# A change to a kernel

A Trainium2 kernel in raw Bass. Each change is traced through the code before it is run; then its result is given, and at the end why.

## The inputs

From the reference program:

~~~python
kernel_name = 'mk_dlrm_tower_d1_rec_r8_d3adf9'
~~~

The reference program's inputs, by name, type and shape:

~~~text
dense_ctx: float32 [1024, 16]
ids: int32 [1024, 39]
tbl_0: float32 [12500, 16]
tbl_1: float32 [125000, 16]
tbl_2: float32 [1250, 16]
tbl_3: float32 [1000, 16]
tbl_4: float32 [1250, 16]
tbl_5: float32 [1250, 16]
tbl_6: float32 [1000, 16]
tbl_7: float32 [1000, 16]
tbl_8: float32 [125000, 16]
tbl_9: float32 [12500, 16]
tbl_10: float32 [1250, 16]
tbl_11: float32 [1250, 16]
tbl_12: float32 [1000, 16]
tbl_13: float32 [12500, 16]
tbl_14: float32 [125000, 16]
tbl_15: float32 [125000, 16]
tbl_16: float32 [12500, 16]
tbl_17: float32 [125000, 16]
tbl_18: float32 [12500, 16]
tbl_19: float32 [1250, 16]
tbl_20: float32 [1250, 16]
tbl_21: float32 [1250, 16]
tbl_22: float32 [1000, 16]
tbl_23: float32 [12500, 16]
tbl_24: float32 [1000, 16]
tbl_25: float32 [125000, 16]
tbl_26: float32 [1250, 16]
tbl_27: float32 [1250, 16]
tbl_28: float32 [12500, 16]
tbl_29: float32 [12500, 16]
tbl_30: float32 [125000, 16]
tbl_31: float32 [1250, 16]
tbl_32: float32 [125000, 16]
tbl_33: float32 [12500, 16]
tbl_34: float32 [125000, 16]
tbl_35: float32 [12500, 16]
tbl_36: float32 [1000, 16]
tbl_37: float32 [125000, 16]
tbl_38: float32 [12500, 16]
W_top1: float32 [272, 512]
b_top1: float32 [512]
W_top2: float32 [512, 256]
b_top2: float32 [256]
W_top3: float32 [256, 1]
L0_rec_W0: float32 [1521, 128]
L0_rec_W1: float32 [4992, 128]
~~~

## The kernel

This version passes the check below.

~~~python
from contextlib import ExitStack
import numpy as np
import concourse.bass as bass
import concourse.mybir as mybir
FIELDS, DIM, BATCH, OUT = 39, 16, 1024, 128
TILE = 128
TILES, PAIRS = BATCH // TILE, BATCH // TILE // 2
CHUNKS = 4
COLS = TILE * DIM // CHUNKS
OFFSETS = list(range(1, 20)) + [0]
SLOTS = [3] * 6 + [2]
STEPS = len(SLOTS)
ROWS = [s * FIELDS for s in SLOTS]
STACK = 3 * FIELDS
GROUP = 128 // DIM
GROUPS = 4
PART = 32
EXT = FIELDS + 1
PAIR = 2 * TILE
CTX, H1, H2 = 16, 512, 256
Z_RING = 4
SUM_AT = [(n // 24, n // 6 % 4, n % 6) for n in range(6, 30)]
TOP_AT = [(1, 1, 2), (1, 1, 4), (1, 2, 2), (1, 2, 4), (1, 3, 2), (1, 3, 3), (1, 3, 4)]
SPLIT_AT = [(2, 2), (2, 4), (2, 6), (3, 0)]
def build(nc, dense_t, ids, tables, w0_mn, w0_nm, w1, wt1, bt1, wt2, bt2, wt3,
          pick, ident, mask, out):
    f32, f32r, bf16, i32 = mybir.dt.float32, mybir.dt.float32r, mybir.dt.bfloat16, mybir.dt.int32
    ALU, ACT = mybir.AluOpType, mybir.ActivationFunctionType
    with ExitStack() as ctx:
        def sbuf(name, shape, dt=f32):
            return ctx.enter_context(nc.sbuf_tensor(name, shape, dt))
        def sem(name):
            return ctx.enter_context(nc.semaphore(name))
        w0_sb = sbuf("w0_sb", [STACK, STEPS, OUT])
        w0_other = sbuf("w0_other", [STACK, STEPS, OUT])
        w0_hi = sbuf("w0_hi", [STACK, STEPS, OUT], f32r)
        w0_lo = sbuf("w0_lo", [STACK, STEPS, OUT], f32r)
        w1_sb = sbuf("w1_sb", [OUT, FIELDS, OUT])
        wt1_sb = sbuf("wt1_sb", [128, 2, H1])
        wt1_ctx = sbuf("wt1_ctx", [CTX, H1])
        wt2_sb = sbuf("wt2_sb", [128, H1 // 128, H2])
        wt3_sb = sbuf("wt3_sb", [128, H2 // 128])
        bt1_sb = sbuf("bt1_sb", [128, H1 // 128])
        bt2_sb = sbuf("bt2_sb", [128, H2 // 128])
        pick_in_sb = sbuf("pick_in_sb", [STACK, len(OFFSETS) * FIELDS + STACK])
        pick_all = sbuf("pick_all", [STACK, len(OFFSETS) * FIELDS + STACK], bf16)
        pick_sb = pick_all[:, 0:len(OFFSETS) * FIELDS]
        copies_sb = pick_all[:, len(OFFSETS) * FIELDS:]
        ident_sb = sbuf("ident_sb", [128, 128])
        ident_bf = sbuf("ident_bf", [128, 128], bf16)
        mask_sb = sbuf("mask_sb", [128, GROUP])
        ids_sb = sbuf("ids_sb", [TILE, TILES, FIELDS], i32)
        ids_now = sbuf("ids_now", [TILE, 2, FIELDS], i32)
        rows_sb = sbuf("rows_sb", [TILE, 2, FIELDS * DIM])
        parts_sb = sbuf("parts_sb", [TILE, DIM, STACK], bf16)
        rest_sb = sbuf("rest_sb", [TILE, DIM, FIELDS])
        gate_sb = sbuf("gate_sb", [1, 2])
        xt_sb = sbuf("xt_sb", [STACK, 2, TILE, DIM], bf16)
        a_sb = sbuf("a_sb", [STACK, 2, COLS])
        z_sb = sbuf("z_sb", [STACK, Z_RING, COLS])
        z_hi = sbuf("z_hi", [STACK, Z_RING, COLS], f32r)
        z_lo = sbuf("z_lo", [STACK, Z_RING, COLS], f32r)
        x1t_sb = sbuf("x1t_sb", [OUT, COLS])
        x1g_sb = sbuf("x1g_sb", [128, GROUPS, OUT])
        xd_sb = sbuf("xd_sb", [128, 2, GROUPS, GROUP, EXT])
        g_sb = sbuf("g_sb", [OUT, 2, EXT, PAIR])
        z2_sb = sbuf("z2_sb", [OUT, PAIR])
        ctx_sb = sbuf("ctx_sb", [CTX, PAIR])
        h1_sb = sbuf("h1_sb", [128, H1 // 128, PAIR])
        h2_sb = sbuf("h2_sb", [128, H2 // 128, PAIR])
        y_sb = sbuf("y_sb", [1, PAIRS, PAIR])
        ring = [ctx.enter_context(nc.psum_tensor(f"ring{k}", [128, COLS], f32)) for k in range(3)]
        acc = [ctx.enter_context(nc.psum_tensor(f"acc{k}", [128, COLS], f32)) for k in range(2)]
        turn = ctx.enter_context(nc.psum_tensor("turn", [128, COLS], f32))
        g_ps = ctx.enter_context(nc.psum_tensor("g_ps", [128, COLS], f32))
        top_ps = ctx.enter_context(nc.psum_tensor("top_ps", [128, COLS], f32))
        turn_bf = turn[:, :].bitcast(bf16)
        ids_in = sem("ids_in")
        pick_in = sem("pick_in")
        pick_ready = sem("pick_ready")
        w0_in = sem("w0_in")
        mask_in = sem("mask_in")
        top_in = sem("top_in")
        bias_in = sem("bias_in")
        ctx_in = sem("ctx_in")
        ident_bf_ready = sem("ident_bf_ready")
        w0_folded = sem("w0_folded")
        mask_set = sem("mask_set")
        ids_copied = sem("ids_copied")
        gate_passed = sem("gate_passed")
        gathered = [sem("gathered_even"), sem("gathered_odd")]
        split_step = sem("split_step")
        xt_turned = sem("xt_turned")
        xt_ready = sem("xt_ready")
        a_picked = sem("a_picked")
        a_ready = sem("a_ready")
        b_picked = sem("b_picked")
        z_ready = sem("z_ready")
        zh_ready = sem("zh_ready")
        zl_ready = sem("zl_ready")
        w0_done = sem("w0_done")
        x1t_ready = sem("x1t_ready")
        x1_turned = sem("x1_turned")
        x1g_ready = sem("x1g_ready")
        xg_picked = sem("xg_picked")
        xd_ready = sem("xd_ready")
        g_done = sem("g_done")
        g_ready = sem("g_ready")
        top_done = sem("top_done")
        top_ready = sem("top_ready")
        stored = sem("stored")
        def wait(engine, semaphore, value):
            if isinstance(value, int) and value <= 0:
                return
            engine.wait_ge(semaphore, value)
        def by_pairs(engine, pair):
            pair(0, True, False)
            with engine.Fori(1, PAIRS - 1) as i:
                pair(i, False, False)
            pair(PAIRS - 1, False, True)
        block = ctx.enter_context(nc.Block())
        @block.sync
        def _(sp):
            full = STEPS - 1
            sp.dma_start(ids_sb[:, :, :], ids.rearrange("(t p) f -> p t f", p=TILE)).then_inc(ids_in, 16)
            sp.dma_start(ident_sb[:, :], ident).then_inc(mask_in, 16)
            sp.dma_start(mask_sb[:, :], mask).then_inc(mask_in, 16)
            sp.dma_start(pick_in_sb[:, :], pick).then_inc(pick_in, 16)
            for weights, dst in ((w0_mn, w0_sb), (w0_nm, w0_other)):
                sp.dma_start(dst[:, 0:full, :],
                             weights[0:full * STACK, :].rearrange("(t p) o -> p t o", p=STACK)).then_inc(w0_in, 16)
                left = weights.shape[0] - full * STACK
                sp.dma_start(dst[0:left, full, :], weights[full * STACK:, :]).then_inc(w0_in, 16)
            sp.dma_start(w1_sb[:, :, :], w1.rearrange("(m n) o -> n m o", n=OUT)).then_inc(top_in, 16)
            sp.dma_start(wt1_sb[:, :, :], wt1[0:2 * OUT, :].rearrange("(c p) h -> p c h", p=128)).then_inc(top_in, 16)
            sp.dma_start(wt1_ctx[:, :], wt1[2 * OUT:, :]).then_inc(top_in, 16)
            sp.dma_start(wt2_sb[:, :, :], wt2.rearrange("(c p) h -> p c h", p=128)).then_inc(top_in, 16)
            sp.dma_start(wt3_sb[:, :], wt3).then_inc(top_in, 16)
            sp.dma_start(bt1_sb[:, :], bt1).then_inc(bias_in, 16)
            sp.dma_start(bt2_sb[:, :], bt2).then_inc(bias_in, 16)
            def pair(j):
                wait(sp, top_done, 8 * j - 3)
                sp.dma_start(ctx_sb[:, :], dense_t[:, bass.ds(j * PAIR, PAIR)]).then_inc(ctx_in, 16)
            pair(0)
            with sp.Fori(1, PAIRS) as j:
                pair(j)
            sp.wait_ge(top_ready, 8 * PAIRS + 1)
            sp.dma_start(out, y_sb[:, :, :].rearrange("p j b -> p (j b)")).then_inc(stored, 16)
            sp.wait_ge(stored, 16)
        @block.gpsimd
        def _(pool):
            nc.gpsimd.memset(gate_sb[:, :], 0.0).then_inc(gate_passed, 1)
            pool.wait_ge(ids_in, 16)
            def pair(i, first, last):
                for u in range(2):
                    t = 2 * i + u
                    wait(pool, gathered[u], 16 * FIELDS * i)
                    nc.gpsimd.tensor_copy(ids_now[:, u, :], ids_sb[:, bass.ds(t, 1), :].rearrange(
                        "p t f -> p (t f)")).then_inc(ids_copied, 1)
                    pool.wait_ge(gate_passed, t + 1)
                    wait(pool, split_step, 4 * (t - 2) + 2)
                    pool.wait_ge(ids_copied, t + 1)
                    nc.gpsimd.tensor_tensor(gate_sb[:, 1:2], gate_sb[:, 0:1], gate_sb[:, 0:1],
                                            ALU.add).then_inc(gate_passed, 1)
                    for f in range(FIELDS):
                        nc.gpsimd.indirect_dma_start(
                            rows_sb[:, u, f * DIM:(f + 1) * DIM], None, tables[f],
                            bass.IndirectOffsetOnAxis(ap=ids_now[:, u, f:f + 1], axis=0)).then_inc(gathered[u], 16)
            by_pairs(pool, pair)
        @block.vector
        def _(dve):
            full = STEPS - 1
            dve.wait_ge(w0_in, 64)
            nc.vector.tensor_tensor(w0_sb[:, 0:full, :], w0_sb[:, 0:full, :], w0_other[:, 0:full, :],
                                    ALU.add).then_inc(w0_folded, 1)
            nc.vector.tensor_tensor(w0_sb[0:FIELDS, full, :], w0_sb[0:FIELDS, full, :],
                                    w0_other[0:FIELDS, full, :], ALU.add).then_inc(w0_folded, 1)
            dve.wait_ge(w0_folded, 2)
            nc.vector.tensor_copy(w0_hi[:, 0:full, :], w0_sb[:, 0:full, :]).then_inc(w0_folded, 1)
            nc.vector.tensor_copy(w0_hi[0:ROWS[full], full, :], w0_sb[0:ROWS[full], full, :]).then_inc(w0_folded, 1)
            dve.wait_ge(w0_folded, 4)
            nc.vector.tensor_tensor(w0_lo[:, 0:full, :], w0_sb[:, 0:full, :], w0_hi[:, 0:full, :].bitcast(f32),
                                    ALU.subtract).then_inc(w0_folded, 1)
            nc.vector.tensor_tensor(w0_lo[0:ROWS[full], full, :], w0_sb[0:ROWS[full], full, :],
                                    w0_hi[0:ROWS[full], full, :].bitcast(f32), ALU.subtract).then_inc(w0_folded, 1)
            dve.wait_ge(mask_in, 32)
            nc.vector.tensor_copy(ident_bf[:, :], ident_sb[:, :]).then_inc(ident_bf_ready, 1)
            dve.wait_ge(pick_in, 16)
            nc.vector.tensor_copy(pick_all[:, :], pick_in_sb[:, :]).then_inc(pick_ready, 1)
            for half in range(2):
                for g in range(GROUPS):
                    nc.vector.tensor_copy(xd_sb[:, half, g, :, FIELDS], mask_sb[:, :]).then_inc(mask_set, 1)
            def split(t, u, step):
                rows = rows_sb[:, u, :].rearrange("p (m d) -> p d m", d=DIM)
                part = [parts_sb[:, :, k * FIELDS:(k + 1) * FIELDS] for k in range(3)]
                if step == 0:
                    dve.wait_ge(gathered[u], 8 * FIELDS * (t - u + 2))
                    wait(dve, xt_turned, 2 * t)
                    nc.vector.tensor_copy(part[0], rows).then_inc(split_step, 1)
                    return
                dve.wait_ge(split_step, 4 * t + step)
                if step == 1:
                    nc.vector.tensor_tensor(rest_sb[:, :, :], rows, part[0], ALU.subtract).then_inc(split_step, 1)
                elif step == 2:
                    nc.vector.tensor_copy(part[1], rest_sb[:, :, :]).then_inc(split_step, 1)
                else:
                    nc.vector.tensor_tensor(part[2], rest_sb[:, :, :], part[1], ALU.subtract).then_inc(split_step, 1)
            def product(c, q, s):
                rows, slot = ROWS[s], (q * STEPS + s) % Z_RING
                if s == 0:
                    dve.wait_ge(a_ready, c + 1)
                dve.wait_ge(b_picked, STEPS * c + s + 1)
                wait(dve, zl_ready, STEPS * c + s - Z_RING + 1)
                where = ring[(0, 1, 2, 0, 1, 0, 1)[s]]
                nc.vector.tensor_tensor(z_sb[0:rows, slot, :], where[0:rows, :], a_sb[0:rows, q % 2, :],
                                        ALU.mult).then_inc(z_ready, 1)
            def rest(c, q, s):
                rows, slot = ROWS[s], (q * STEPS + s) % Z_RING
                dve.wait_ge(zh_ready, STEPS * c + s + 1)
                wait(dve, w0_done, STEPS * c + s - Z_RING + 1)
                nc.vector.tensor_tensor(z_lo[0:rows, slot, :], z_sb[0:rows, slot, :],
                                        z_hi[0:rows, slot, :].bitcast(f32), ALU.subtract).then_inc(zl_ready, 1)
            def diagonal(c, q, half):
                if half == 0:
                    dve.wait_ge(xg_picked, c + 1)
                    wait(dve, g_done, GROUPS * (c - 1))
                g0, shape = 2 * half, [128, 2, GROUP, FIELDS]
                x = ring[2][:, g0 * FIELDS:(g0 + 2) * FIELDS].rearrange("p (g m) -> p g m", g=2)
                nc.vector.tensor_tensor(
                    xd_sb[:, q % 2, g0:g0 + 2, :, 0:FIELDS], x.unsqueeze(2).to_broadcast(shape),
                    mask_sb[:, :].unsqueeze(1).unsqueeze(3).to_broadcast(shape), ALU.mult).then_inc(xd_ready, 1)
            def chunk(t, u, q, first_tile, last_tile, carried):
                c = CHUNKS * t + q
                for s in range(STEPS):
                    product(c, q, s)
                    if s >= 2:
                        rest(c, q, s - 2)
                    elif carried:
                        rest(c - 1, (q - 1) % CHUNKS, s + 5)
                    if q < 3 and s == 6:
                        diagonal(c, q, 0)
                    if s == 0 and q > 0:
                        diagonal(c - 1, q - 1, 1)
                    if q == 3 and s in (3, 4):
                        diagonal(c, q, s - 3)
                    if (q, s) in SPLIT_AT and not (first_tile or last_tile):
                        split(t + 1, 1 - u, SPLIT_AT.index((q, s)))
            def pair(i, first, last):
                for u in range(2):
                    for q in range(CHUNKS):
                        chunk(2 * i + u, u, q, first and u == 0, last and u == 1, not (first and q == 0))
                    if first and u == 0:
                        for s in (5, 6):
                            rest(3, 3, s)
                        for step in range(4):
                            split(1, 1, step)
            for step in range(4):
                split(0, 0, step)
            by_pairs(dve, pair)
            for s in (5, 6):
                rest(CHUNKS * TILES - 1, 3, s)
        @block.scalar
        def _(act):
            act.wait_ge(bias_in, 32)
            nc.scalar.copy(y_sb[:, 0, 0:1], bt1_sb[0:1, 0:1]).then_inc(top_ready, 1)
            def keep_xt(t, u, half):
                act.wait_ge(xt_turned, 2 * t + half + 1)
                if half == 0:
                    wait(act, xg_picked, CHUNKS * (t - 1))
                nc.scalar.copy(xt_sb[:, u, :, 8 * half:8 * half + 8],
                               turn_bf[0:STACK, :].rearrange("k (d b) -> k b d", d=8)).then_inc(xt_ready, 1)
            def keep_a(c, q):
                act.wait_ge(a_picked, c + 1)
                wait(act, z_ready, STEPS * (c - 1))
                nc.scalar.copy(a_sb[:, q % 2, :], ring[2][0:STACK, :]).then_inc(a_ready, 1)
            def keep_zh(c, q, s):
                rows, slot = ROWS[s], (q * STEPS + s) % Z_RING
                act.wait_ge(z_ready, STEPS * c + s + 1)
                wait(act, w0_done, STEPS * c + s - Z_RING + 1)
                nc.scalar.copy(z_hi[0:rows, slot, :], z_sb[0:rows, slot, :]).then_inc(zh_ready, 1)
            def keep_x1t(c, q):
                act.wait_ge(w0_done, STEPS * (c + 1))
                wait(act, x1_turned, c)
                nc.scalar.copy(x1t_sb[:, :], acc[q % 2][:, :]).then_inc(x1t_ready, 1)
            def keep_x1g(c):
                act.wait_ge(x1_turned, c + 1)
                wait(act, g_done, GROUPS * c)
                nc.scalar.copy(x1g_sb[:, :, :], turn[:, :].rearrange("p (g n) -> p g n", g=GROUPS)
                               ).then_inc(x1g_ready, 1)
            def keep_g(i, u, q, g):
                act.wait_ge(g_done, GROUPS * (CHUNKS * (2 * i + u) + q) + g + 1)
                b0 = u * TILE + (q * GROUPS + g) * GROUP
                nc.scalar.copy(g_sb[:, bass.ds(i % 2, 1), :, b0:b0 + GROUP].rearrange("n s m b -> n (s b) m"),
                               g_ps[:, 0:GROUP * EXT].rearrange("n (b m) -> n b m", m=EXT)).then_inc(g_ready, 1)
            def keep_top(j, k):
                act.wait_ge(top_done, 8 * j + k + 1)
                if k == 0:
                    nc.scalar.copy(z2_sb[:, :], top_ps[:, 0:PAIR]).then_inc(top_ready, 1)
                elif k < 5:
                    nc.scalar.activation(h1_sb[:, k - 1, :], top_ps[:, 0:PAIR], ACT.Relu,
                                         bias=bt1_sb[:, k - 1:k]).then_inc(top_ready, 1)
                elif k < 7:
                    nc.scalar.activation(h2_sb[:, k - 5, :], top_ps[:, 0:PAIR], ACT.Relu,
                                         bias=bt2_sb[:, k - 5:k - 4]).then_inc(top_ready, 1)
                else:
                    nc.scalar.copy(y_sb[:, bass.ds(j, 1), :].rearrange("p j b -> p (j b)"),
                                   top_ps[0:1, 0:PAIR]).then_inc(top_ready, 1)
            def place(i, u, q, back):
                n = CHUNKS * u + q - back
                return (i if n >= 0 else i - 1), n // CHUNKS % 2, n % CHUNKS
            def chunk(i, u, q, first, last):
                t = 2 * i + u
                c = CHUNKS * t + q
                first_tile, last_tile = first and u == 0, last and u == 1
                turns_xt = q == 3 and not (first_tile or last_tile)
                has_before = not (first_tile and q == 0)
                carried = not (first and q == 0)
                tower = {s: TOP_AT.index((u, q, s)) + 1 for s in range(STEPS) if (u, q, s) in TOP_AT and not first}
                keep_zh(c, q, 0)
                if carried and not (first_tile and q == 1):
                    keep_g(*place(i, u, q, 2), 3)
                keep_zh(c, q, 1)
                if carried:
                    keep_x1t(c - 1, (q - 1) % CHUNKS)
                keep_zh(c, q, 2)
                if has_before:
                    keep_x1g(c - 1)
                if (u, q) == (1, 1) and not first:
                    keep_top(i - 1, 0)
                keep_zh(c, q, 3)
                if turns_xt:
                    keep_xt(t + 1, 1 - u, 0)
                if q < 3:
                    keep_a(c + 1, q + 1)
                keep_zh(c, q, 4)
                if has_before:
                    keep_g(*place(i, u, q, 1), 0)
                if turns_xt:
                    keep_xt(t + 1, 1 - u, 1)
                if 2 in tower:
                    keep_top(i - 1, tower[2])
                keep_zh(c, q, 5)
                if has_before:
                    keep_g(*place(i, u, q, 1), 1)
                if 3 in tower:
                    keep_top(i - 1, tower[3])
                keep_zh(c, q, 6)
                if turns_xt:
                    keep_a(c + 1, 0)
                if has_before:
                    keep_g(*place(i, u, q, 1), 2)
                if 4 in tower:
                    keep_top(i - 1, tower[4])
            def finish_chunk(i, u, q):
                c = CHUNKS * (2 * i + u) + q
                keep_g(*place(i, u, q, 1), 3)
                keep_x1t(c, q)
            def pair(i, first, last):
                for u in range(2):
                    for q in range(CHUNKS):
                        chunk(i, u, q, first, last)
                    if first and u == 0:
                        finish_chunk(0, 0, 3)
                        keep_xt(1, 1, 0)
                        keep_xt(1, 1, 1)
                        keep_a(CHUNKS, 0)
            keep_xt(0, 0, 0)
            keep_xt(0, 0, 1)
            keep_a(0, 0)
            by_pairs(act, pair)
            finish_chunk(PAIRS - 1, 1, 3)
            keep_x1g(CHUNKS * TILES - 1)
            for g in range(GROUPS):
                keep_g(PAIRS - 1, 1, 3, g)
            for k in range(8):
                keep_top(PAIRS - 1, k)
        @block.tensor
        def _(pe):
            def turn_xt(t, half):
                if half == 0:
                    pe.wait_ge(split_step, 4 * t + 4)
                    wait(pe, x1g_ready, 4 * t - 1)
                else:
                    pe.wait_ge(xt_ready, 2 * t + 1)
                for d in range(8):
                    last = nc.tensor.transpose(turn_bf[0:STACK, d * TILE:(d + 1) * TILE],
                                               parts_sb[:, 8 * half + d, :], ident_bf[:, :])
                last.then_inc(xt_turned, 1)
            def chunk_of_x(u, q):
                return xt_sb[:, u, PART * q:PART * (q + 1), :].rearrange("k b d -> k (b d)")
            def pick_a(u, q):
                nc.tensor.matmul(ring[2][0:STACK, :], copies_sb, chunk_of_x(u, q),
                                 start=True, stop=True).then_inc(a_picked, 1)
            def pick_b(u, q, s):
                k0 = sum(ROWS[:s])
                nc.tensor.matmul(ring[(0, 1, 2, 0, 1, 0, 1)[s]][0:ROWS[s], :], pick_sb[:, k0:k0 + ROWS[s]],
                                 chunk_of_x(u, q), start=True, stop=True).then_inc(b_picked, 1)
            def weigh(c, q, s):
                pe.wait_ge(zl_ready, STEPS * c + s + 1)
                if s == 0:
                    wait(pe, x1t_ready, c - 1)
                rows, slot = ROWS[s], (q * STEPS + s) % Z_RING
                terms = [(w0_lo, z_hi), (w0_hi, z_hi), (w0_hi, z_lo)]
                for n, (w, z) in enumerate(terms):
                    last = nc.tensor.matmul(acc[q % 2][:, :], w[0:rows, s, :], z[0:rows, slot, :],
                                            start=(s == 0 and n == 0), stop=(s == STEPS - 1 and n == 2))
                last.then_inc(w0_done, 1)
            def pick_x(u, q):
                for g in range(GROUPS):
                    b0 = (q * GROUPS + g) * GROUP
                    last = nc.tensor.matmul(ring[2][:, g * FIELDS:(g + 1) * FIELDS],
                                            xt_sb[:, u, b0:b0 + GROUP, :].rearrange("k b d -> k (b d)"),
                                            pick_sb[:, (len(OFFSETS) - 1) * FIELDS:], start=True, stop=True)
                last.then_inc(xg_picked, 1)
            def turn_x1(c, q, xt_halves):
                pe.wait_ge(x1t_ready, c + 1)
                if q == 3:
                    wait(pe, xt_ready, xt_halves)
                else:
                    wait(pe, x1g_ready, c)
                for g in range(GROUPS):
                    last = nc.tensor.transpose(turn[:, g * OUT:(g + 1) * OUT],
                                               x1t_sb[:, g * 128:(g + 1) * 128], ident_sb[:, :])
                last.then_inc(x1_turned, 1)
            def g_group(c, q, g):
                if g == 0:
                    pe.wait_ge(x1g_ready, c + 1)
                if g % 2 == 0:
                    pe.wait_ge(xd_ready, 2 * c + g // 2 + 1)
                wait(pe, g_ready, GROUPS * c + g)
                nc.tensor.matmul(g_ps[:, 0:GROUP * EXT], x1g_sb[:, g, :],
                                 xd_sb[:, q % 2, g, :, :].rearrange("p b m -> p (b m)"),
                                 start=True, stop=True).then_inc(g_done, 1)
            def sum_x2(j, m0, m1):
                if m0 == 0:
                    pe.wait_ge(top_ready, 8 * j + 1)
                    pe.wait_ge(g_ready, 8 * GROUPS * (j + 1))
                for m in range(m0, m1):
                    last = nc.tensor.matmul(top_ps[:, 0:PAIR], w1_sb[:, m, :], g_of(j, m),
                                            start=(m == 0), stop=(m == FIELDS - 1))
                if m1 == FIELDS:
                    last.then_inc(top_done, 1)
            def g_of(j, m):
                return g_sb[:, bass.ds(j % 2, 1), m, :].rearrange("n s b -> n (s b)")
            def top(j, k):
                pe.wait_ge(top_ready, 8 * j + k + 1)
                dst = top_ps[:, 0:PAIR]
                if k < 5:
                    if k == 1:
                        pe.wait_ge(ctx_in, 16 * (j + 1))
                    h = slice((k - 1) * 128, k * 128)
                    terms = [(wt1_sb[:, 0, h], g_of(j, FIELDS)), (wt1_sb[:, 1, h], z2_sb[:, :]), (wt1_ctx[:, h], ctx_sb[:, :])]
                elif k < 7:
                    h = slice((k - 5) * 128, (k - 4) * 128)
                    terms = [(wt2_sb[:, n, h], h1_sb[:, n, :]) for n in range(H1 // 128)]
                else:
                    dst = top_ps[0:1, 0:PAIR]
                    terms = [(wt3_sb[:, n:n + 1], h2_sb[:, n, :]) for n in range(H2 // 128)]
                for n, (w, x) in enumerate(terms):
                    last = nc.tensor.matmul(dst, w, x, start=(n == 0), stop=(n == len(terms) - 1))
                last.then_inc(top_done, 1)
            def chunk(i, u, q, first, last):
                t = 2 * i + u
                c = CHUNKS * t + q
                first_tile, last_tile = first and u == 0, last and u == 1
                nxt_u, nxt_q = (u, q + 1) if q < 3 else (1 - u, 0)
                alone = q == 3 and (first_tile or last_tile)
                has_before = not (first_tile and q == 0)
                def side(s):
                    if has_before and s == 0:
                        turn_x1(c - 1, (q - 1) % 4, 2 * t + 2)
                    if has_before and s >= 2 and s < 6:
                        g_group(c - 1, (q - 1) % 4, s - 2)
                    if q == 3 and not alone and s in (1, 2):
                        turn_xt(t + 1, s - 1)
                    if (u, q, s) in SUM_AT and not first:
                        n = SUM_AT.index((u, q, s))
                        sum_x2(i - 1, n * FIELDS // len(SUM_AT), (n + 1) * FIELDS // len(SUM_AT))
                    if (u, q, s) in TOP_AT and not first:
                        top(i - 1, TOP_AT.index((u, q, s)) + 1)
                for s in range(STEPS):
                    if s == 0:
                        pe.wait_ge(z_ready, STEPS * c + 1)
                        pick_b(u, q, 3)
                    elif s == 1:
                        pe.wait_ge(z_ready, STEPS * c + 2)
                        pick_b(u, q, 4)
                    elif s == 2:
                        pe.wait_ge(z_ready, STEPS * c + 3)
                        if q < 3:
                            pick_a(u, q + 1)
                        else:
                            pick_x(u, q)
                        pe.wait_ge(z_ready, STEPS * c + 4)
                        pick_b(u, q, 5)
                    elif s == 3:
                        pe.wait_ge(z_ready, STEPS * c + 5)
                        pick_b(u, q, 6)
                    elif s == 4 and not alone:
                        if q < 3:
                            pe.wait_ge(a_ready, c + 2)
                            pick_x(u, q)
                        else:
                            pe.wait_ge(xd_ready, 2 * (c + 1))
                            pe.wait_ge(xt_ready, 2 * t + 4)
                            pick_a(nxt_u, nxt_q)
                        pe.wait_ge(z_ready, STEPS * c + 6)
                        pick_b(nxt_u, nxt_q, 0)
                    elif s == 5 and not alone:
                        pe.wait_ge(z_ready, STEPS * c + 7)
                        pick_b(nxt_u, nxt_q, 1)
                    elif s == 6 and not alone:
                        if q < 3:
                            pe.wait_ge(xd_ready, 2 * (c + 1))
                        else:
                            pe.wait_ge(a_ready, c + 2)
                        pick_b(nxt_u, nxt_q, 2)
                    if s:
                        side(s - 1)
                    weigh(c, q, s)
                side(STEPS - 1)
            def begin(t, u):
                pe.wait_ge(xt_ready, 2 * t + 2)
                wait(pe, xd_ready, 2 * CHUNKS * t)
                pick_a(u, 0)
                wait(pe, z_ready, STEPS * CHUNKS * t)
                pick_b(u, 0, 0)
                pick_b(u, 0, 1)
                pe.wait_ge(a_ready, CHUNKS * t + 1)
                pick_b(u, 0, 2)
            def pair(i, first, last):
                for u in range(2):
                    for q in range(CHUNKS):
                        chunk(i, u, q, first, last)
                    if first and u == 0:
                        turn_xt(1, 0)
                        turn_xt(1, 1)
                        begin(1, 1)
            pe.wait_ge(ident_bf_ready, 1)
            turn_xt(0, 0)
            turn_xt(0, 1)
            pe.wait_ge(pick_ready, 1)
            pe.wait_ge(w0_folded, 6)
            pe.wait_ge(mask_set, 2 * GROUPS)
            pe.wait_ge(top_in, 80)
            begin(0, 0)
            by_pairs(pe, pair)
            turn_x1(CHUNKS * TILES - 1, 3, 0)
            for g in range(GROUPS):
                g_group(CHUNKS * TILES - 1, 3, g)
            sum_x2(PAIRS - 1, 0, FIELDS)
            for k in range(1, 8):
                top(PAIRS - 1, k)
def _constants():
    pick = np.zeros((3, FIELDS, len(OFFSETS), FIELDS), np.float32)
    for n, k in enumerate(OFFSETS):
        for m in range(FIELDS):
            pick[:, (m + k) % FIELDS, n, m] = 1
    copies = np.zeros((3, FIELDS, 3, FIELDS), np.float32)
    for m in range(FIELDS):
        copies[:, m, :, m] = 1
    mask = np.zeros((GROUP, DIM, GROUP), np.float32)
    for b in range(GROUP):
        mask[b, :, b] = 1
    return {"pick": np.concatenate([pick.reshape(STACK, -1), copies.reshape(STACK, -1)], 1),
            "ident": np.eye(128, dtype=np.float32), "mask": mask.reshape(128, GROUP)}
def kernel(**inputs):
    import concourse.bacc as _bacc
    from concourse.bass_utils import run_bass_kernel_spmd as _run
    nc = _bacc.Bacc("TRN2", target_bir_lowering=False, num_devices=1)
    w0 = np.asarray(inputs["L0_rec_W0"]).reshape(FIELDS, FIELDS, OUT)
    m = np.arange(FIELDS)
    arrays = {
        "in_dense_t": np.ascontiguousarray(np.asarray(inputs["dense_ctx"]).T),
        "in_ids": np.asarray(inputs["ids"]),
        "in_w0_mn": np.concatenate([w0[m, (m + k) % FIELDS] for k in OFFSETS]),
        "in_w0_nm": np.concatenate([w0[(m + k) % FIELDS, m] for k in OFFSETS if k]),
        "in_w1": np.asarray(inputs["L0_rec_W1"]),
        "in_wt1": np.asarray(inputs["W_top1"]), "in_bt1": np.asarray(inputs["b_top1"]).reshape(-1, 128).T,
        "in_wt2": np.asarray(inputs["W_top2"]), "in_bt2": np.asarray(inputs["b_top2"]).reshape(-1, 128).T,
        "in_wt3": np.asarray(inputs["W_top3"]).reshape(-1, 128).T,
    }
    arrays.update({f"in_{n}": a for n, a in _constants().items()})
    arrays.update({f"in_tbl_{f}": np.asarray(inputs[f"tbl_{f}"]) for f in range(FIELDS)})
    arrays = {n: np.ascontiguousarray(a) for n, a in arrays.items()}
    ap = {n[3:]: nc.dram_tensor(n, a.shape, mybir.dt.from_np(a.dtype), kind="ExternalInput").ap()
          for n, a in arrays.items()}
    out = nc.dram_tensor("out_y", (1, BATCH), mybir.dt.float32, kind="ExternalOutput").ap()
    build(nc, ap["dense_t"], ap["ids"], [ap[f"tbl_{f}"] for f in range(FIELDS)], ap["w0_mn"], ap["w0_nm"],
          ap["w1"], ap["wt1"], ap["bt1"], ap["wt2"], ap["bt2"], ap["wt3"],
          ap["pick"], ap["ident"], ap["mask"], out)
    r = _run(nc, [arrays], core_ids=[0])
    return np.asarray(r.results[0]["out_y"]).reshape(BATCH, 1)
~~~

## The check

Each version is built for the chip and then run in the instruction-level simulator with its race detector on. The run must end, and the outputs must be finite and agree with the reference within bounds. A version can fail by a data race, a semaphore race, a deadlock, NaN or inf, wrong values, a read of memory that it has not written, or a refusal by the build. The simulator fills memory that was never written with NaN and refuses most reads of bytes that still belong to an earlier tile.

## Change 1, to the kernel above

~~~diff
--- before.py
+++ after.py
@@ -19,9 +19,10 @@
 PAIR = 2 * TILE
 CTX, H1, H2 = 16, 512, 256
 Z_RING = 4
-SUM_AT = [(n // 24, n // 6 % 4, n % 6) for n in range(6, 30)]
-TOP_AT = [(1, 1, 2), (1, 1, 4), (1, 2, 2), (1, 2, 4), (1, 3, 2), (1, 3, 3), (1, 3, 4)]
-SPLIT_AT = [(2, 2), (2, 4), (2, 6), (3, 0)]
+SUM_AT = [(n // 24, n // 6 % 4, n % 6) for n in range(6, 33)]
+TOP_AT = [(1, 1, 4), (1, 2, 1), (1, 2, 3), (1, 2, 4), (1, 3, 1), (1, 3, 3), (1, 3, 4)]
+SPLIT_AT = [[(2, 4), (2, 6), (3, 0), (3, 0)], [(2, 3), (2, 4), (2, 5), (2, 5)], [(1, 2), (1, 4), (1, 6), (2, 0)]]
+TURN_AT = [[(3, 1), (3, 2)], [(2, 5), (2, 6)], [(2, 1), (2, 2)]]
 def build(nc, dense_t, ids, tables, w0_mn, w0_nm, w1, wt1, bt1, wt2, bt2, wt3,
           pick, ident, mask, out):
     f32, f32r, bf16, i32 = mybir.dt.float32, mybir.dt.float32r, mybir.dt.bfloat16, mybir.dt.int32
@@ -113,6 +114,10 @@
             if isinstance(value, int) and value <= 0:
                 return
             engine.wait_ge(semaphore, value)
+        def kind(first, u):
+            return u if first else 2
+        def late_a(first, u, q):
+            return first and u == 0 and q == 3
         def by_pairs(engine, pair):
             pair(0, True, False)
             with engine.Fori(1, PAIRS - 1) as i:
@@ -229,7 +234,7 @@
                 nc.vector.tensor_tensor(
                     xd_sb[:, q % 2, g0:g0 + 2, :, 0:FIELDS], x.unsqueeze(2).to_broadcast(shape),
                     mask_sb[:, :].unsqueeze(1).unsqueeze(3).to_broadcast(shape), ALU.mult).then_inc(xd_ready, 1)
-            def chunk(t, u, q, first_tile, last_tile, carried):
+            def chunk(t, u, q, first, last_tile, carried):
                 c = CHUNKS * t + q
                 for s in range(STEPS):
                     product(c, q, s)
@@ -237,26 +242,24 @@
                         rest(c, q, s - 2)
                     elif carried:
                         rest(c - 1, (q - 1) % CHUNKS, s + 5)
-                    if q < 3 and s == 6:
+                    if late_a(first, u, q):
+                        if s in (4, 5):
+                            diagonal(c, q, s - 4)
+                    elif s == 6:
                         diagonal(c, q, 0)
-                    if s == 0 and q > 0:
-                        diagonal(c - 1, q - 1, 1)
-                    if q == 3 and s in (3, 4):
-                        diagonal(c, q, s - 3)
-                    if (q, s) in SPLIT_AT and not (first_tile or last_tile):
-                        split(t + 1, 1 - u, SPLIT_AT.index((q, s)))
+                    if s == 0 and carried and not late_a(first, 1 - u, (q - 1) % CHUNKS):
+                        diagonal(c - 1, (q - 1) % CHUNKS, 1)
+                    for step in range(4):
+                        if SPLIT_AT[kind(first, u)][step] == (q, s) and not last_tile:
+                            split(t + 1, 1 - u, step)
             def pair(i, first, last):
                 for u in range(2):
                     for q in range(CHUNKS):
-                        chunk(2 * i + u, u, q, first and u == 0, last and u == 1, not (first and q == 0))
-                    if first and u == 0:
-                        for s in (5, 6):
-                            rest(3, 3, s)
-                        for step in range(4):
-                            split(1, 1, step)
+                        chunk(2 * i + u, u, q, first, last and u == 1, not (first and (u, q) == (0, 0)))
             for step in range(4):
                 split(0, 0, step)
             by_pairs(dve, pair)
+            diagonal(CHUNKS * TILES - 1, 3, 1)
             for s in (5, 6):
                 rest(CHUNKS * TILES - 1, 3, s)
         @block.scalar
@@ -311,46 +314,45 @@
             def chunk(i, u, q, first, last):
                 t = 2 * i + u
                 c = CHUNKS * t + q
-                first_tile, last_tile = first and u == 0, last and u == 1
-                turns_xt = q == 3 and not (first_tile or last_tile)
-                has_before = not (first_tile and q == 0)
-                carried = not (first and q == 0)
-                tower = {s: TOP_AT.index((u, q, s)) + 1 for s in range(STEPS) if (u, q, s) in TOP_AT and not first}
+                last_tile = last and u == 1
+                has_before = not (first and (u, q) == (0, 0))
+                has_two_before = has_before and not (first and (u, q) == (0, 1))
+                with_a = not (last_tile and q == 3)
+                def behind(s):
+                    if (q, s) in TURN_AT[kind(first, u)] and not last_tile:
+                        keep_xt(t + 1, 1 - u, TURN_AT[kind(first, u)].index((q, s)))
+                    if (u, q, s) in TOP_AT and not first:
+                        keep_top(i - 1, TOP_AT.index((u, q, s)) + 1)
                 keep_zh(c, q, 0)
-                if carried and not (first_tile and q == 1):
+                if has_two_before:
                     keep_g(*place(i, u, q, 2), 3)
                 keep_zh(c, q, 1)
-                if carried:
+                if has_before:
                     keep_x1t(c - 1, (q - 1) % CHUNKS)
                 keep_zh(c, q, 2)
                 if has_before:
                     keep_x1g(c - 1)
-                if (u, q) == (1, 1) and not first:
-                    keep_top(i - 1, 0)
                 keep_zh(c, q, 3)
-                if turns_xt:
-                    keep_xt(t + 1, 1 - u, 0)
-                if q < 3:
-                    keep_a(c + 1, q + 1)
+                behind(1)
+                if with_a and not late_a(first, u, q):
+                    keep_a(c + 1, (q + 1) % CHUNKS)
                 keep_zh(c, q, 4)
                 if has_before:
                     keep_g(*place(i, u, q, 1), 0)
-                if turns_xt:
-                    keep_xt(t + 1, 1 - u, 1)
-                if 2 in tower:
-                    keep_top(i - 1, tower[2])
+                behind(2)
+                if (u, q) == (1, 1) and not first:
+                    keep_top(i - 1, 0)
                 keep_zh(c, q, 5)
                 if has_before:
                     keep_g(*place(i, u, q, 1), 1)
-                if 3 in tower:
-                    keep_top(i - 1, tower[3])
+                behind(3)
                 keep_zh(c, q, 6)
-                if turns_xt:
+                if late_a(first, u, q):
                     keep_a(c + 1, 0)
                 if has_before:
                     keep_g(*place(i, u, q, 1), 2)
-                if 4 in tower:
-                    keep_top(i - 1, tower[4])
+                for s in (4, 5, 6):
+                    behind(s)
             def finish_chunk(i, u, q):
                 c = CHUNKS * (2 * i + u) + q
                 keep_g(*place(i, u, q, 1), 3)
@@ -359,11 +361,6 @@
                 for u in range(2):
                     for q in range(CHUNKS):
                         chunk(i, u, q, first, last)
-                    if first and u == 0:
-                        finish_chunk(0, 0, 3)
-                        keep_xt(1, 1, 0)
-                        keep_xt(1, 1, 1)
-                        keep_a(CHUNKS, 0)
             keep_xt(0, 0, 0)
             keep_xt(0, 0, 1)
             keep_a(0, 0)
@@ -376,10 +373,10 @@
                 keep_top(PAIRS - 1, k)
         @block.tensor
         def _(pe):
-            def turn_xt(t, half):
+            def turn_xt(t, half, c):
                 if half == 0:
                     pe.wait_ge(split_step, 4 * t + 4)
-                    wait(pe, x1g_ready, 4 * t - 1)
+                    wait(pe, x1g_ready, c)
                 else:
                     pe.wait_ge(xt_ready, 2 * t + 1)
                 for d in range(8):
@@ -412,10 +409,10 @@
                                             xt_sb[:, u, b0:b0 + GROUP, :].rearrange("k b d -> k (b d)"),
                                             pick_sb[:, (len(OFFSETS) - 1) * FIELDS:], start=True, stop=True)
                 last.then_inc(xg_picked, 1)
-            def turn_x1(c, q, xt_halves):
+            def turn_x1(c, xt_halves):
                 pe.wait_ge(x1t_ready, c + 1)
-                if q == 3:
-                    wait(pe, xt_ready, xt_halves)
+                if xt_halves is not None:
+                    pe.wait_ge(xt_ready, xt_halves)
                 else:
                     wait(pe, x1g_ready, c)
                 for g in range(GROUPS):
@@ -462,22 +459,30 @@
             def chunk(i, u, q, first, last):
                 t = 2 * i + u
                 c = CHUNKS * t + q
-                first_tile, last_tile = first and u == 0, last and u == 1
+                last_tile = last and u == 1
                 nxt_u, nxt_q = (u, q + 1) if q < 3 else (1 - u, 0)
-                alone = q == 3 and (first_tile or last_tile)
-                has_before = not (first_tile and q == 0)
+                more = not (last_tile and q == 3)
+                has_before = not (first and (u, q) == (0, 0))
+                a_late = late_a(first, u, q)
                 def side(s):
                     if has_before and s == 0:
-                        turn_x1(c - 1, (q - 1) % 4, 2 * t + 2)
+                        if q == 3 and not (last_tile or late_a(first, u, q)):
+                            turn_x1(c - 1, 2 * t + 4)
+                        else:
+                            turn_x1(c - 1, 2 * t + 2 if first and (u, q) == (1, 0) else None)
                     if has_before and s >= 2 and s < 6:
                         g_group(c - 1, (q - 1) % 4, s - 2)
-                    if q == 3 and not alone and s in (1, 2):
-                        turn_xt(t + 1, s - 1)
+                    if (q, s) in TURN_AT[kind(first, u)] and not last_tile:
+                        turn_xt(t + 1, TURN_AT[kind(first, u)].index((q, s)), c)
                     if (u, q, s) in SUM_AT and not first:
                         n = SUM_AT.index((u, q, s))
                         sum_x2(i - 1, n * FIELDS // len(SUM_AT), (n + 1) * FIELDS // len(SUM_AT))
                     if (u, q, s) in TOP_AT and not first:
                         top(i - 1, TOP_AT.index((u, q, s)) + 1)
+                def next_a():
+                    if q == 3:
+                        pe.wait_ge(xt_ready, 2 * t + 4)
+                    pick_a(nxt_u, nxt_q)
                 for s in range(STEPS):
                     if s == 0:
                         pe.wait_ge(z_ready, STEPS * c + 1)
@@ -487,33 +492,32 @@
                         pick_b(u, q, 4)
                     elif s == 2:
                         pe.wait_ge(z_ready, STEPS * c + 3)
-                        if q < 3:
-                            pick_a(u, q + 1)
+                        if a_late or not more:
+                            pick_x(u, q)
                         else:
-                            pick_x(u, q)
+                            next_a()
                         pe.wait_ge(z_ready, STEPS * c + 4)
                         pick_b(u, q, 5)
                     elif s == 3:
                         pe.wait_ge(z_ready, STEPS * c + 5)
                         pick_b(u, q, 6)
-                    elif s == 4 and not alone:
-                        if q < 3:
+                    elif s == 4 and more:
+                        if a_late:
+                            pe.wait_ge(xd_ready, 2 * (c + 1))
+                            next_a()
+                        else:
                             pe.wait_ge(a_ready, c + 2)
                             pick_x(u, q)
+                        pe.wait_ge(z_ready, STEPS * c + 6)
+                        pick_b(nxt_u, nxt_q, 0)
+                    elif s == 5 and more:
+                        pe.wait_ge(z_ready, STEPS * c + 7)
+                        pick_b(nxt_u, nxt_q, 1)
+                    elif s == 6 and more:
+                        if a_late:
+                            pe.wait_ge(a_ready, c + 2)
                         else:
                             pe.wait_ge(xd_ready, 2 * (c + 1))
-                            pe.wait_ge(xt_ready, 2 * t + 4)
-                            pick_a(nxt_u, nxt_q)
-                        pe.wait_ge(z_ready, STEPS * c + 6)
-                        pick_b(nxt_u, nxt_q, 0)
-                    elif s == 5 and not alone:
-                        pe.wait_ge(z_ready, STEPS * c + 7)
-                        pick_b(nxt_u, nxt_q, 1)
-                    elif s == 6 and not alone:
-                        if q < 3:
-                            pe.wait_ge(xd_ready, 2 * (c + 1))
-                        else:
-                            pe.wait_ge(a_ready, c + 2)
                         pick_b(nxt_u, nxt_q, 2)
                     if s:
                         side(s - 1)
@@ -532,20 +536,16 @@
                 for u in range(2):
                     for q in range(CHUNKS):
                         chunk(i, u, q, first, last)
-                    if first and u == 0:
-                        turn_xt(1, 0)
-                        turn_xt(1, 1)
-                        begin(1, 1)
             pe.wait_ge(ident_bf_ready, 1)
-            turn_xt(0, 0)
-            turn_xt(0, 1)
+            turn_xt(0, 0, 0)
+            turn_xt(0, 1, 0)
             pe.wait_ge(pick_ready, 1)
             pe.wait_ge(w0_folded, 6)
             pe.wait_ge(mask_set, 2 * GROUPS)
             pe.wait_ge(top_in, 80)
             begin(0, 0)
             by_pairs(pe, pair)
-            turn_x1(CHUNKS * TILES - 1, 3, 0)
+            turn_x1(CHUNKS * TILES - 1, None)
             for g in range(GROUPS):
                 g_group(CHUNKS * TILES - 1, 3, g)
             sum_x2(PAIRS - 1, 0, FIELDS)
~~~

### Trace

1. The diff, in order.
- Constants: `SUM_AT` grows from 24 to 27 entries; `TOP_AT` moves; `SPLIT_AT` becomes three schedules; `TURN_AT` is new.
- Helpers: `kind` picks schedule 0, 1 or 2; `late_a` is true only for chunk (0,3) of the first pair.
- Vector: `diagonal` and `split` move (`ring[2]`, `xd_sb`, `parts_sb`); the block after the first tile is removed; one final `diagonal` is added.
- Scalar: `keep_xt`, `keep_a`, `keep_top` move (`turn`, `xt_sb`, `a_sb`, `top_ps`); `finish_chunk(0, 0, 3)` and its followers are removed.
- Tensor: `turn_xt` takes `c`, `turn_x1` takes `xt_halves`; at q=3, `pick_a` and `pick_x` swap places; `begin(1, 1)` is removed.

2. Do the lists cover all work? n=6..32 ends with (1,1,0), (1,1,1), (1,1,2). `n * FIELDS // len(SUM_AT)` starts at 0 and ends at 27*39//27 = 39, and every piece has at least one m. `top_done` rises once, at m1 == 39. The first sum sits at (0,1,0), where `g_ready` must reach 32(j+1). The last such `keep_g` is place(i,0,1,2), g=3, right after `keep_zh(c, q, 0)` in the same chunk. It needs only a `g_done` from the previous chunk, so the wait is met.

3. The `turn` bank, steady tiles. In chunk q=2, side(0) issues `turn_x1(c-1)`. Side(1) issues `turn_xt(t+1, 0, c)`, which waits for `x1g_ready` c, so chunk c-1 has been copied out. Half 1 waits for `xt_ready` 2(t+1)+1. The next user is `turn_x1` at q=3, waiting for 2t+4, both halves copied. In the last tile nothing turns xt, and `None` selects `x1g_ready`, c-1 there.

4. The same bank in pair 0. Tile 0 turns at (3,1), (3,2). Its chunk 3 calls `turn_x1(2, None)`, waiting for `x1g_ready` 2. `turn_xt(1, 0, 3)` waits for 3. The next `turn_x1(3, ...)` is at (1,0), t=1, with 2t+2 = 4: both halves of tile 1. Tile 1 turns at (2,5), (2,6); (1,3) waits for 2·1+4 = 6. All three schedules have matching counts.

5. Can these turns block Scalar? In kind 1, Scalar reaches `behind(5)` after `keep_zh(...,6)` and `keep_g(...,2)`. Tensor does group 3 and then half 0 at side(5). Group 3 needs `keep_g` 2, which precedes `behind(5)`. Before that, s=6 waits for `xd_ready` 2(c+1), which Vector gives at s=0 of chunk c+1 after `rest(c, q, 5)`; that rest needs `keep_zh` 5, already issued. Half 1 at side(6) waits for `xt_ready` 5, given by `behind(5)`. No cycle here.

6. Splits before turns. Kind 2 ends splitting at (2,0), its turn is at (2,1). Kind 0 ends at (3,0), turn at (3,1). Kind 1 ends at (2,5), turn at (2,5), where Vector needs nothing from that turn. The doubled entries (3,0), (3,0) are walked by `for step in range(4)`, so steps 2 and 3 both run, step 3 behind `split_step` 4t+3. Step 0 of tile t+1 waits for `xt_turned` 2t+2, so tile t's reads of `parts_sb` are finished. Its data count, e.g. tile 2: 8·39·4 = 1248 = two gathers of 39·16, is right. Pool overwrites `rows_sb` only after `split_step` 4(t-2)+2, behind the subtraction that last reads rows.

7. Is `xt_sb[1-u]` overwritten while tile t-1 is still being read? `keep_xt` waits for `xt_turned` 2(t+1)+half+1 and `xg_picked` 4t. Tile t-1's last reads are `pick_b(...,6)` at s=3 and `pick_x` at s=4 (at s=2 in the late chunk), both earlier on Tensor than the turn. The Trainium skill's TensorE page states that matmuls complete in program order, so the turn's increment covers them.

8. `ring[2]` at an ordinary q=3. At s=2, `z_ready` 7c+3 frees it, `next_a` waits for `xt_ready` 2t+4 (given in q=2 for kinds 1 and 2), and `pick_a` writes. At s=4, `a_ready` c+2 precedes `pick_x`. At s=6, `xd_ready` 2(c+1) precedes `pick_b(..., 2)`. Vector produces that count with diagonal 0 at s=6 and diagonal 1 at s=0 of the next chunk, after `product(c+1, q, 0)`. That product needs `a_ready` c+2 and the `pick_b` of index 0 from s=4, both present, plus `zl_ready` 7c+4 from `rest` 3 at s=5.

9. `ring[2]` in the late chunk c=3. At s=2 `pick_x` writes. Vector reads at s=4 and s=5. Tensor waits at s=4 for `xd_ready` 8: product 5 needs `b_picked` 27, issued at s=2, and `zl_ready` 23, from `rest` 1; `rest` 3 needs `zh_ready` 25. All are available with weigh 0..3 issued. Then `next_a` waits for `xt_ready` 4: Scalar gives half 1 in `behind(2)` after group 0's copy, and that group was at side(2), s=3. At s=6 `a_ready` 5 comes from `keep_a(c + 1, 0)` after `keep_zh` 6, whose `w0_done` 24 is already there. Vector in (1,0) skips diagonal(3,1) by `not late_a(first, 1 - u, ...)`, so there is no double count.

10. Does anything depend on the removed drain? `rest(3,3,5..6)` now comes by `carried`; `keep_g(...,3)`, `keep_x1t`, `keep_x1g` and group work for chunk 3 come in (1,0) through `has_before` and `has_two_before`: place(0,1,0,2) gives n=2, tile 0, q=2. The `z_sb` slots continue too: 27%4=3, then 0, because 28 is a multiple of 4. `a_sb[0]` is written after `z_ready` 7c, when chunk c-1 has been multiplied.

11. Tower order. `keep_top(i - 1, 0)` sits in (1,1) after `behind(2)`; the sum ended at side(2). `top` 1 is at side(4), with group 2 ahead of it needing `keep_g` 1, which follows `keep_top` 0: satisfied. k=2 at (1,2,1) needs `keep_top` 1 from the end of (1,1). There Tensor issues turn half 0, then top 2; Scalar's `behind(1)` copies in that same order, before `keep_a`. k=3 and k=4 lie at sides 3 and 4, with copies after `keep_g` 1 and 2. k=5,6,7 at (1,3) follow likewise. `g_sb[i%2]` is rewritten from (0,1) on, after pair i-2's tower was copied in (1,3) of pair i-1.

12. The tail. Chunk 31 has `more` false: `pick_x` at s=2, diagonal 0 at s=6, diagonal 1 after the loop, so `xd_ready` reaches 64. `turn_x1(31, None)` waits for `x1g_ready` 31, and the final groups find their counts. No new operand type or memory appears; only positions move.

13. Weighing: every moved wait has its count and an acyclic producer, and no removed block leaves work undone. The riskiest new access is the early `pick_a` of the next tile into `ring[2]` at q=3, s=2, closed by `pe.wait_ge(xt_ready, 2 * t + 4)` behind `z_ready` 7c+3. The forecast is a pass; the remaining doubt is a missed cross-engine cycle.

Verdict before the run: it passes the check (chance of passing: 89 in 100).

### Result

The version passed the check.

## Why change 1 passed

A near version deadlocked:

~~~text
DeadlockException: Deadlock detected!
simulate(): machine quiescent with 39 timeline(s) still parked — deadlock:
  core 0 I-1079: parked on SemWait { wait: SyncWait { sync_type: semaphore, id: 119, ant_name: Some("a_ready"), wait_mode: sem_ge_imm, wait_value: Some(5), wait_reg: None }, receive_overhead_ns: 11 }
  core 0 I-2459: parked on SemWait { wait: SyncWait { sync_type: semaphore, id: 130, ant_name: Some("g_done"), wait_mode: sem_ge_imm, wait_value: Some(10), wait_reg: None }, receive_overhead_ns: 8 }
[cut]
~~~

From that version to this one (the hunks that bear on the fault; 5 others are left out):

~~~diff
--- before.py
+++ after.py
@@ -22,6 +22,6 @@
 SUM_AT = [(n // 24, n // 6 % 4, n % 6) for n in range(6, 33)]
 TOP_AT = [(1, 1, 4), (1, 2, 1), (1, 2, 3), (1, 2, 4), (1, 3, 1), (1, 3, 3), (1, 3, 4)]
-SPLIT_AT = {True: [(2, 4), (2, 6), (3, 0), (3, 1)], False: [(1, 2), (1, 4), (1, 6), (2, 0)]}
-TURN_AT = {True: [(3, 2), (3, 3)], False: [(2, 1), (2, 2)]}
+SPLIT_AT = [[(2, 4), (2, 6), (3, 0), (3, 0)], [(2, 3), (2, 4), (2, 5), (2, 5)], [(1, 2), (1, 4), (1, 6), (2, 0)]]
+TURN_AT = [[(3, 1), (3, 2)], [(2, 5), (2, 6)], [(2, 1), (2, 2)]]
 def build(nc, dense_t, ids, tables, w0_mn, w0_nm, w1, wt1, bt1, wt2, bt2, wt3,
           pick, ident, mask, out):
@@ -115,6 +115,8 @@
                 return
             engine.wait_ge(semaphore, value)
-        def late_a(first, q):
-            return first and q == 3
+        def kind(first, u):
+            return u if first else 2
+        def late_a(first, u, q):
+            return first and u == 0 and q == 3
         def by_pairs(engine, pair):
             pair(0, True, False)
@@ -317,6 +320,6 @@
                 with_a = not (last_tile and q == 3)
                 def behind(s):
-                    if (q, s) in TURN_AT[first] and not last_tile:
-                        keep_xt(t + 1, 1 - u, TURN_AT[first].index((q, s)))
+                    if (q, s) in TURN_AT[kind(first, u)] and not last_tile:
+                        keep_xt(t + 1, 1 - u, TURN_AT[kind(first, u)].index((q, s)))
                     if (u, q, s) in TOP_AT and not first:
                         keep_top(i - 1, TOP_AT.index((u, q, s)) + 1)
@@ -460,12 +464,15 @@
                 more = not (last_tile and q == 3)
                 has_before = not (first and (u, q) == (0, 0))
-                a_late = late_a(first, q)
+                a_late = late_a(first, u, q)
                 def side(s):
                     if has_before and s == 0:
-                        turn_x1(c - 1, (q - 1) % 4, t, first)
+                        if q == 3 and not (last_tile or late_a(first, u, q)):
+                            turn_x1(c - 1, 2 * t + 4)
+                        else:
+                            turn_x1(c - 1, 2 * t + 2 if first and (u, q) == (1, 0) else None)
                     if has_before and s >= 2 and s < 6:
                         g_group(c - 1, (q - 1) % 4, s - 2)
-                    if (q, s) in TURN_AT[first] and not last_tile:
-                        turn_xt(t + 1, TURN_AT[first].index((q, s)), c)
+                    if (q, s) in TURN_AT[kind(first, u)] and not last_tile:
+                        turn_xt(t + 1, TURN_AT[kind(first, u)].index((q, s)), c)
                     if (u, q, s) in SUM_AT and not first:
                         n = SUM_AT.index((u, q, s))
~~~

The tightest place is chunk (0,3) of the first pair. At s == 4 Tensor calls `next_a()`, which runs `pe.wait_ge(xt_ready, 2 * t + 4)`, that is 4, and only afterwards `side(3)`. Both halves of tile 1 must therefore be turned by `side(2)`. `TURN_AT` gives `[(3, 1), (3, 2)]` for kind 0, and Scalar copies half 1 in `behind(2)`, before it needs group 1.

The near version had `True: [(3, 2), (3, 3)]`. Half 1 was turned in `side(3)`, behind the very wait that needed its copy. Group 1 of chunk 2 is also in `side(3)`, so `g_done` stopped at 9. The printed park on `g_done` 10 is GROUPS * 2 + 1 + 1, Scalar's `keep_g` for group 1, which stands ahead of `behind(3)`, where half 1 would be copied. With `pick_a` never issued, `a_ready` stays at 4. The park on 5 is likely Vector's `product(4, 0, 0)`. Tensor's own park on `xt_ready` falls in the cut part and is inferred from the code.

The deciding rule comes from the code: a wait cannot be met by work placed later on the same queue when the other engine also needs that work.

On a chip. No chip run of this version is shown, and a pass in the simulator leaves that open.

The trace in hindsight. The forecast was right. Step 9 decided it: it put the half 1 copy in `behind(2)`, after a group issued in `side(2)` at s=3, ahead of the `xt_ready` 4 wait at s=4. Its counts recompute: `b_picked` 27, `zl_ready` 23, `zh_ready` 25, `w0_done` 24, `a_ready` 5. Step 5 closes the same kind of risk for tile 1 in its new place at (2,5), (2,6), and step 8 closes the ordinary q=3 order. No step rested on left-out lines. The pass settles, for the simulator, the doubt in step 13 about a missed cross-engine cycle.

To carry over. When transposes or picks move within a software-pipelined chunk, list each queue's order inside one step, and check that every wait before `side(s - 1)` rests only on work placed earlier on that queue, including what the other engine's copies queued ahead of the awaited one need.
